# Slot order of the transposed-probability evacuations on the vector and scalar engines, and the softmax reciprocal split into a narrow reciprocal and a broadcast copy

A Trainium2 kernel in raw Bass, reviewed for correctness before it was run.

## The reference

~~~python
import numpy as np
import jax
import jax.numpy as jnp
def _softmax(x, axis=-1):
    return jax.nn.softmax(x, axis=axis)
def _gelu(x):
    return jax.nn.gelu(x, approximate=True)
def _silu(x):
    return jax.nn.silu(x)
def _sigmoid(x):
    return jax.nn.sigmoid(x)
def _layernorm(x, axis=-1, eps=1e-05):
    m = jnp.mean(x, axis=axis, keepdims=True)
    v = jnp.var(x, axis=axis, keepdims=True)
    return (x - m) / jnp.sqrt(v + eps)
def _scatter_add(tgt, idx, src, axis=0):
    return tgt.at[idx].add(src)
def _segment_sum(src, seg, n):
    return jax.ops.segment_sum(src, seg, n)
kernel_name = 'mk_seq_preln_d1_jaxref_r2_c3366b'
def setup_inputs(seed: int=0):
    np.random.seed(seed)
    _w = jnp.asarray
    def _L0_attn_setup():
        import jax, jax.numpy as jnp
        import numpy as np
        RSQRT2 = 2 ** (-0.5)
        B, S, D_IN = (2, 2048, 512)
        H, D_HEAD = (8, 64)
        QK_DIM = H * D_HEAD
        V_DIM = H * D_HEAD
        OUT_DIM = D_IN
        LN_EPS = 1e-05
        def _layernorm(y, gamma, beta):
            mu = jnp.mean(y, axis=-1, keepdims=True)
            var = jnp.mean(jnp.square(y - mu), axis=-1, keepdims=True)
            return (y - mu) * jax.lax.rsqrt(var + LN_EPS) * gamma + beta
        key = jax.random.key(seed)
        ks = jax.random.split(key, 8)
        def lecun(k, fan_in, shape):
            return jax.random.normal(k, shape, dtype=jnp.float32) * (1.0 / np.sqrt(fan_in))
        return {'x': jax.random.normal(ks[0], (B, S, D_IN), dtype=jnp.float32), 'W_qk': lecun(ks[1], D_IN, (D_IN, 2 * QK_DIM)), 'b_qk': jnp.zeros((2 * QK_DIM,), jnp.float32), 'W_v': lecun(ks[2], D_IN, (D_IN, V_DIM)), 'b_v': jnp.zeros((V_DIM,), jnp.float32), 'W_out': lecun(ks[3], V_DIM, (V_DIM, OUT_DIM)), 'b_out': jnp.zeros((OUT_DIM,), jnp.float32), 'ln_gamma': jnp.ones((OUT_DIM,), jnp.float32), 'ln_beta': jnp.zeros((OUT_DIM,), jnp.float32)}
    _L0_attn_in = _L0_attn_setup()
    def _L0_ffn_setup():
        import jax, jax.numpy as jnp
        import numpy as np
        DIM = 512
        def _reference_tuple_inner(x, W_r, W_k, W_v, mu_r, mu_k):
            B, T, C = x.shape
            x_prev = jnp.concatenate([jnp.zeros((B, 1, C), x.dtype), x[:, :-1, :]], axis=1)
            xr = mu_r * x + (1.0 - mu_r) * x_prev
            xk = mu_k * x + (1.0 - mu_k) * x_prev
            r = jax.nn.sigmoid(jnp.einsum('btc,dc->btd', xr, W_r))
            k = jnp.einsum('btc,dc->btd', xk, W_k)
            k_act = jnp.square(jax.nn.relu(k))
            out = r * jnp.einsum('btc,dc->btd', k_act, W_v)
            new_state = x[:, -1, :]
            return (out, new_state)
        key = jax.random.key(seed)
        ks = jax.random.split(key, 6)
        B, T, C = (8, 1024, DIM)
        x = jax.random.normal(ks[0], (B, T, C), dtype=jnp.float32)
        s = 1.0 / np.sqrt(C)
        W_r = jax.random.uniform(ks[1], (C, C), jnp.float32, -s, s)
        W_k = jax.random.uniform(ks[2], (C, C), jnp.float32, -s, s)
        W_v = jax.random.uniform(ks[3], (C, C), jnp.float32, -s, s)
        mu_r = jax.random.uniform(ks[4], (C,), jnp.float32)
        mu_k = jax.random.uniform(ks[5], (C,), jnp.float32)
        return {'x': x, 'W_r': W_r, 'W_k': W_k, 'W_v': W_v, 'mu_r': mu_r, 'mu_k': mu_k}
    _L0_ffn_in = _L0_ffn_setup()
    _d = {'L0_attn_x': _L0_attn_in['x'], 'L0_attn_W_qk': _L0_attn_in['W_qk'], 'L0_attn_b_qk': _L0_attn_in['b_qk'], 'L0_attn_W_v': _L0_attn_in['W_v'], 'L0_attn_b_v': _L0_attn_in['b_v'], 'L0_attn_W_out': _L0_attn_in['W_out'], 'L0_attn_b_out': _L0_attn_in['b_out'], 'L0_attn_ln_gamma': _L0_attn_in['ln_gamma'], 'L0_attn_ln_beta': _L0_attn_in['ln_beta'], 'L0_ffn_W_r': _L0_ffn_in['W_r'], 'L0_ffn_W_k': _L0_ffn_in['W_k'], 'L0_ffn_W_v': _L0_ffn_in['W_v'], 'L0_ffn_mu_r': _L0_ffn_in['mu_r'], 'L0_ffn_mu_k': _L0_ffn_in['mu_k']}
    _x0 = _d['L0_attn_x']
    _d['L0_attn_x'] = jax.random.normal(jax.random.fold_in(jax.random.key(seed), 1), (8, 1024, 512), dtype=_x0.dtype)
    del _x0
    return _d
def reference(L0_attn_x, L0_attn_W_qk, L0_attn_b_qk, L0_attn_W_v, L0_attn_b_v, L0_attn_W_out, L0_attn_b_out, L0_attn_ln_gamma, L0_attn_ln_beta, L0_ffn_W_r, L0_ffn_W_k, L0_ffn_W_v, L0_ffn_mu_r, L0_ffn_mu_k):
    def _L0_attn_ref(x, W_qk, b_qk, W_v, b_v, W_out, b_out, ln_gamma, ln_beta):
        import jax, jax.numpy as jnp
        import numpy as np
        RSQRT2 = 2 ** (-0.5)
        B, S, D_IN = (2, 2048, 512)
        H, D_HEAD = (8, 64)
        QK_DIM = H * D_HEAD
        V_DIM = H * D_HEAD
        OUT_DIM = D_IN
        LN_EPS = 1e-05
        def _layernorm(y, gamma, beta):
            mu = jnp.mean(y, axis=-1, keepdims=True)
            var = jnp.mean(jnp.square(y - mu), axis=-1, keepdims=True)
            return (y - mu) * jax.lax.rsqrt(var + LN_EPS) * gamma + beta
        b, s, _ = x.shape
        scale = D_HEAD ** (-0.5)
        qk = x @ W_qk + b_qk
        qk = qk.reshape(b, s, H, D_HEAD, 2)
        q, k = (qk[..., 0], qk[..., 1])
        v = (x @ W_v + b_v).reshape(b, s, H, D_HEAD)
        sim = jnp.einsum('bihd,bjhd->bhij', q, k) * scale
        attn = jax.nn.softmax(sim, axis=-1)
        o = jnp.einsum('bhij,bjhd->bihd', attn, v)
        o = o.reshape(b, s, V_DIM)
        y = _layernorm(o @ W_out + b_out, ln_gamma, ln_beta)
        return (y + x) * RSQRT2
    def _L0_ffn_ref(x, W_r, W_k, W_v, mu_r, mu_k):
        import jax, jax.numpy as jnp
        import numpy as np
        DIM = 512
        def _reference_tuple_inner(x, W_r, W_k, W_v, mu_r, mu_k):
            B, T, C = x.shape
            x_prev = jnp.concatenate([jnp.zeros((B, 1, C), x.dtype), x[:, :-1, :]], axis=1)
            xr = mu_r * x + (1.0 - mu_r) * x_prev
            xk = mu_k * x + (1.0 - mu_k) * x_prev
            r = jax.nn.sigmoid(jnp.einsum('btc,dc->btd', xr, W_r))
            k = jnp.einsum('btc,dc->btd', xk, W_k)
            k_act = jnp.square(jax.nn.relu(k))
            out = r * jnp.einsum('btc,dc->btd', k_act, W_v)
            new_state = x[:, -1, :]
            return (out, new_state)
        return _reference_tuple_inner(x, W_r, W_k, W_v, mu_r, mu_k)[0]
    x = L0_attn_x
    x = x + _L0_attn_ref(_layernorm(x, axis=-1), L0_attn_W_qk, L0_attn_b_qk, L0_attn_W_v, L0_attn_b_v, L0_attn_W_out, L0_attn_b_out, L0_attn_ln_gamma, L0_attn_ln_beta)
    x = x + _L0_ffn_ref(_layernorm(x, axis=-1), L0_ffn_W_r, L0_ffn_W_k, L0_ffn_W_v, L0_ffn_mu_r, L0_ffn_mu_k)
    return x
_drawn_inputs = setup_inputs
def setup_inputs(seed=0):
    import zlib
    import numpy as np
    out = dict(_drawn_inputs(seed))
    spreads = {'L0_attn_b_qk': (0.0, 0.493),
     'L0_attn_b_v': (0.0, 0.1),
     'L0_attn_b_out': (0.0, 0.1),
     'L0_attn_ln_gamma': (1.0, 0.2),
     'L0_attn_ln_beta': (0.0, 0.1)}
    factors = {'L0_ffn_W_r': 5.355, 'L0_ffn_mu_r': 8.0}
    for name, (base, spread) in spreads.items():
        noise = np.random.default_rng([zlib.crc32(name.encode()), seed]).standard_normal(out[name].shape)
        drawn = base * np.exp(spread * noise) if base else spread * noise
        out[name] = jnp.asarray(drawn.astype(out[name].dtype))
    for name, factor in factors.items():
        out[name] = (out[name] * factor).astype(out[name].dtype)
    return out
~~~

## The kernel before

This version passed the check below.

Parts that the change does not touch are left out, as marked.

~~~python
from contextlib import ExitStack
import concourse.bass as bass
from concourse import mybir
F32 = mybir.dt.float32
F32R = mybir.dt.float32r
ALU = mybir.AluOpType
ACT = mybir.ActivationFunctionType
AX_X = mybir.AxisListType.X
P = 128
B, T, C = 8, 1024, 512
HEADS, DH = 8, 64
KC = C // P
TT = T // P
HALF = T // 2
SLOTS = HEADS * TT
LAST_SLOT = SLOTS + 6
QUAD = 4
EPS = 1e-5
RSQRT2 = 2.0 ** -0.5
SCALE = DH ** -0.5
def f32(ap):
    return ap.bitcast(F32)
def query_tile(r):
    return r // 2 + (TT // 2) * (r % 2)
def attention_pass(nc, x, w_qk, b_qk, w_v, b_v, o_scratch, ln1_stats, ident):
    with ExitStack() as ctx:
        def sb(name, shape, dt=F32):
            return ctx.enter_context(nc.sbuf_tensor(name, shape, dt))
        def sem(name):
            return ctx.enter_context(nc.semaphore(name))
        wqk_hi = sb("wqk_hi", [P, KC, HEADS, 2, DH], F32R)
        wqk_lo = sb("wqk_lo", [P, KC, HEADS, 2, DH], F32R)
        wv_hi = sb("wv_hi", [P, KC, C], F32R)
        wv_lo = sb("wv_lo", [P, KC, C], F32R)
        bqk = sb("bqk", [P, HEADS])
        bv = sb("bv", [P, C])
        xT_hi = sb("xT_hi", [P, KC, T], F32R)
        xT_lo = sb("xT_lo", [P, KC, T], F32R)
        q_hilo = [sb(f"q_hilo{i}", [P, T], F32R) for i in range(2)]
        k_hihi = [sb(f"k_hihi{i}", [P, T], F32R) for i in range(2)]
        k_lolo = [sb(f"k_lolo{i}", [P, T], F32R) for i in range(2)]
        v = sb("v", [P, TT, C])
        probs = [sb(f"probs{i}", [P, T]) for i in range(3)]
        probsT = sb("probsT", [P, 2, TT, 2, 2 * P])
        neg_max = sb("neg_max", [P, 2, TT])
        row_sum = sb("row_sum", [P, 2, TT])
        inv_wide = sb("inv_wide", [P, 2, TT, DH])
        inv_cols = sb("inv_cols", [P, HALF])
        oT = [sb(f"oT{i}", [P, HALF]) for i in range(2)]
        xb = sb("xb", [P, TT, C])
        xhat = [sb(f"xhat{i}", [P, C]) for i in range(2)]
        bn6 = sb("bn6", [P, TT, 6])
        mean_var = sb("mean_var", [P, TT, 2])
        rstd = sb("rstd", [P, TT])
        neg_half = sb("neg_half", [P, TT])
        eps = sb("eps", [P, TT])
        wqk_raw = probsT[:, 0].rearrange("p a b c -> p (a b c)").rearrange("p (k h d s) -> p k h d s", k=KC, h=HEADS, s=2)
        wv_raw = probsT[:, 1].rearrange("p a b c -> p (a b c)")[:, 0:KC * C].rearrange("p (k n) -> p k n", k=KC)
        ps_scores = [ctx.enter_context(nc.psum_tensor(f"ps_scores{i}", [P, T], F32)) for i in range(2)]
        ps_turnA = ctx.enter_context(nc.psum_tensor("ps_turnA", [P, 4, P], F32))
        ps_turnB = ctx.enter_context(nc.psum_tensor("ps_turnB", [P, 4, P], F32))
        ps_o = ctx.enter_context(nc.psum_tensor("ps_o", [P, HALF], F32))
        ps_misc = ctx.enter_context(nc.psum_tensor("ps_misc", [P, HALF], F32))
        misc4 = ps_misc[:, :].rearrange("p (k n) -> p k n", k=KC)
        w_in = sem("w_in")
        w_split = sem("w_split")
        x_in = [sem(f"x_in{i}") for i in range(4)]
        bn_done = sem("bn_done")
        bn_step = sem("bn_step")
        eps_done = sem("eps_done")
        rstd_done = sem("rstd_done")
        half_set = sem("half_set")
        xhat_done = sem("xhat_done")
        xhatT_done = sem("xhatT_done")
        xT_hi_done = sem("xT_hi_done")
        xT_lo_done = sem("xT_lo_done")
        qk_done = sem("qk_done")
        qk_hi_done = sem("qk_hi_done")
        qk_lo_done = sem("qk_lo_done")
        k_copied = [sem(f"k_copied{i}") for i in range(2)]
        v_done = sem("v_done")
        v_stored = sem("v_stored")
        scores_done = sem("scores_done")
        max_done = sem("max_done")
        exp_done = sem("exp_done")
        turnA_done = sem("turnA_done")
        turnB_done = sem("turnB_done")
        turnA_stored = sem("turnA_stored")
        turnB_stored = sem("turnB_stored")
        pv_done = sem("pv_done")
        inv_done = sem("inv_done")
        inv_turned = sem("inv_turned")
        inv_stored = sem("inv_stored")
        o_done = sem("o_done")
        oT_free = [sem(f"oT_free{i}") for i in range(2)]
        ident_set = sem("ident_set")
        stats_kept = sem("stats_kept")
        x_tiles = x.rearrange("b (t p) c -> b p t c", p=P)
        with nc.Block() as block:
            @block.sync
            def _(sp):
                sp.dma_start(wqk_raw, w_qk.rearrange("(k p) (h d s) -> p k h d s", p=P, h=HEADS, s=2)).then_inc(w_in, 16)
                sp.dma_start(wv_raw, w_v.rearrange("(k p) n -> p k n", p=P)).then_inc(w_in, 16)
                bqk_view = b_qk.rearrange("(h d s) -> s d h", h=HEADS, s=2)
                for s in range(2):
                    sp.dma_start(bqk[s * DH:(s + 1) * DH, :], bqk_view[s], allow_slow_non_contiguous=True).then_inc(w_in, 16)
                sp.dma_start(bv[:, :], b_v.rearrange("(o n) -> o n", o=1).broadcast_to([P, C])).then_inc(w_in, 16)
                def load_x(b, i):
                    sp.dma_start(xb[:, 2 * i:2 * i + 2, :], x_tiles[b][:, 2 * i:2 * i + 2, :]).then_inc(x_in[i], 16)
                def copy_k(b, h):
                    sp.wait_ge(qk_lo_done, 16 * b + 2 * h + 2)
                    sp.dma_start(f32(k_hihi[h % 2][0:DH, :]), f32(k_hihi[h % 2][DH:P, :])).then_inc(k_copied[h % 2], 16)
                    sp.dma_start(f32(k_lolo[h % 2][0:DH, :]), f32(k_lolo[h % 2][DH:P, :])).then_inc(k_copied[h % 2], 16)
                def store_o(b, h):
                    sp.wait_ge(o_done, 8 * b + h + 1)
                    for half in range(2):
                        sp.dma_start(o_scratch[b][half, h, :, :],
                                     oT[h % 2][half * DH:(half + 1) * DH, :]).then_inc(oT_free[h % 2], 16)
                for i in range(4):
                    load_x(0, i)
                copy_k(0, 0)
                def entry(b, last):
                    for h in range(HEADS + 1):
                        if h == 0 and not last:
                            sp.wait_ge(xhat_done, 8 * b + 8)
                        if h < 4 and not last:
                            load_x(b + 1, h)
                        if h < HEADS - 1:
                            copy_k(b, h + 1)
                        if h == HEADS and not last:
                            copy_k(b + 1, 0)
                        if h >= 1:
                            store_o(b, h - 1)
                with sp.Fori(0, B - 1) as b:
                    entry(b, False)
                entry(B - 1, True)
                for i in range(2):
                    sp.wait_ge(oT_free[i], 16 + 128 * B)
            @block.gpsimd
            def _(pool):
                pool.memset(ident[:, :], 0.0).then_inc(ident_set, 1)
                pool.wait_ge(ident_set, 1)
                pool.affine_select(out=ident[:, :], in_=ident[:, :], compare_op=ALU.not_equal, fill=1.0, base=0,
                                   pattern=[[-1, P]], channel_multiplier=1).then_inc(ident_set, 1)
                pool.memset(neg_half[:, :], -0.5).then_inc(half_set, 1)
                pool.memset(eps[:, :], EPS).then_inc(half_set, 1)
                pool.wait_ge(half_set, 2)
                def rstd_of(b):
                    pool.wait_ge(bn_done, b + 1)
                    pool.tensor_tensor(rstd[:, :], mean_var[:, :, 1], eps[:, :], ALU.add).then_inc(eps_done, 1)
                    pool.wait_ge(eps_done, b + 1)
                    pool.tensor_tensor(rstd[:, :], rstd[:, :], neg_half[:, :], ALU.pow).then_inc(rstd_done, 1)
                rstd_of(0)
                with pool.Fori(0, B - 1) as b:
                    rstd_of(b + 1)
            @block.vector
            def _(dve):
                for i in range(2):
                    dve.memset(oT[i][:, :], 0.0).then_inc(oT_free[i], 16)
                dve.wait_ge(w_in, 80)
                steps = 0
                for kc in range(KC):
                    for s, scale in enumerate((SCALE, 1.0)):
                        raw = wqk_raw[:, kc, :, :, s]
                        dve.tensor_scalar(wqk_hi[:, kc, :, s, :], raw, scale, None, ALU.mult).then_inc(w_split, 1)
                        steps += 1
                        dve.wait_ge(w_split, steps)
                        dve.scalar_tensor_tensor(wqk_lo[:, kc, :, s, :], raw, scale, f32(wqk_hi[:, kc, :, s, :]),
                                                 ALU.mult, ALU.subtract).then_inc(w_split, 1)
                        steps += 1
                dve.tensor_copy(wv_hi[:, :, :], wv_raw).then_inc(w_split, 1)
                dve.tensor_scalar(bqk[0:DH, :], bqk[0:DH, :], SCALE, None, ALU.mult).then_inc(w_split, 1)
                dve.wait_ge(w_split, steps + 2)
                dve.tensor_tensor(wv_lo[:, :, :], wv_raw, f32(wv_hi[:, :, :]), ALU.subtract).then_inc(w_split, 1)
                def stats(b, t):
                    dve.wait_ge(x_in[t // 2], 16 * b + 16)
                    dve.bn_stats(bn6[:, t, :], xb[:, t, :]).then_inc(bn_step, 1)
                def aggregate():
                    for t in range(TT):
                        ins = dve.bn_aggr(mean_var[:, t, :], bn6[:, t, :])
                    ins.then_inc(bn_done, 1)
                def keep_stats(b):
                    dve.wait_ge(rstd_done, b + 1)
                    dve.tensor_copy(ln1_stats[:, bass.ds(b * TT, TT), 0], mean_var[:, :, 0])
                    dve.tensor_copy(ln1_stats[:, bass.ds(b * TT, TT), 1], rstd[:, :]).then_inc(stats_kept, 1)
                def normalise(b, t):
                    if t >= 2:
                        dve.wait_ge(xhatT_done, 8 * b + t - 1)
                    dve.tensor_scalar(xhat[t % 2][:, :], xb[:, t, :], mean_var[:, t, 0:1], rstd[:, t:t + 1],
                                      ALU.subtract, ALU.mult).then_inc(xhat_done, 1)
                def store_xT_lo(b, t):
                    dve.wait_ge(xT_hi_done, 8 * b + t + 1)
                    cols = slice(t * P, (t + 1) * P)
                    dve.tensor_tensor(xT_lo[:, :, cols], misc4, f32(xT_hi[:, :, cols]),
                                      ALU.subtract).then_inc(xT_lo_done, 1)
                def store_qk_lo(b, h, half):
                    dve.wait_ge(qk_hi_done, 16 * b + 2 * h + half + 1)
                    cols = slice(half * HALF, (half + 1) * HALF)
                    i = h % 2
                    dve.scalar_tensor_tensor(q_hilo[i][DH:P, cols], ps_misc[0:DH, :], bqk[0:DH, h:h + 1],
                                             f32(q_hilo[i][0:DH, cols]), ALU.add, ALU.subtract)
                    dve.scalar_tensor_tensor(k_lolo[i][DH:P, cols], ps_misc[DH:P, :], bqk[DH:P, h:h + 1],
                                             f32(k_hihi[i][DH:P, cols]), ALU.add, ALU.subtract).then_inc(qk_lo_done, 1)
                for t in range(TT):
                    stats(0, t)
                dve.wait_ge(bn_step, TT)
                aggregate()
                keep_stats(0)
                for t in range(TT):
                    normalise(0, t)
                    if t >= 1:
                        store_xT_lo(0, t - 1)
                store_xT_lo(0, TT - 1)
                for half in range(2):
                    store_qk_lo(0, 0, half)
                def entry(b, last):
                    for t in range(TT):
                        dve.wait_ge(v_done, 8 * b + t + 1)
                        dve.tensor_tensor(v[:, t, :], ps_scores[t // 2 % 2][:, t % 2 * HALF:(t % 2 + 1) * HALF],
                                          bv[:, :], ALU.add).then_inc(v_stored, 1)
                    for n in range(LAST_SLOT + 1):
                        h, r = n // TT, n % TT
                        if r == 6 and h >= 1:
                            dve.wait_ge(pv_done, 8 * b + h)
                            dve.wait_ge(inv_stored, 8 * b + h)
                            dve.wait_ge(oT_free[(h - 1) % 2], 128 * b + 16 + 32 * ((h - 1) // 2))
                            dve.tensor_tensor(oT[(h - 1) % 2][:, :], ps_o[:, :], inv_cols[:, :],
                                              ALU.mult).then_inc(o_done, 1)
                        if n == 6 * TT and not last:
                            dve.wait_ge(bn_step, 8 * b + 16)
                        if n < SLOTS:
                            dve.wait_ge(scores_done, 64 * b + n + 1)
                            dve.tensor_reduce(neg_max[:, h % 2, r:r + 1], ps_scores[n % 2][:, :], AX_X, ALU.max,
                                              negate=True).then_inc(max_done, 1)
                        if r == 1 and h >= 1:
                            dve.wait_ge(exp_done, 64 * b + 8 * h)
                            dve.reciprocal(inv_wide[:, (h - 1) % 2, :, :],
                                           row_sum[:, (h - 1) % 2, :].unsqueeze(2).broadcast_to([P, TT, DH])).then_inc(inv_done, 1)
                        if r in (2, 5) and h < HEADS - 1:
                            store_qk_lo(b, h + 1, r // 3)
                        if r in (2, 5) and h == HEADS and not last:
                            store_qk_lo(b + 1, 0, r // 3)
                        if not last:
                            if h == 5:
                                stats(b + 1, r)
                            if h == 6 and r == 0:
                                aggregate()
                            if h == 6 and r == 5:
                                keep_stats(b + 1)
                            if h == 6 and r >= 6:
                                normalise(b + 1, r - 6)
                            if 57 <= n <= 64:
                                store_xT_lo(b + 1, n - 57)
                            if 57 <= n <= 62:
                                normalise(b + 1, n - 55)
                        if 2 <= n < SLOTS + 2:
                            m = n - 2
                            dve.wait_ge(turnB_done, 64 * b + m + 1)
                            dve.tensor_copy(probsT[:, m // QUAD % 2, 4:8, m % 2, m % QUAD // 2 * P:(m % QUAD // 2 + 1) * P],
                                            ps_turnB[:, :, :]).then_inc(turnB_stored, 1)
                with dve.Fori(0, B - 1) as b:
                    entry(b, False)
                entry(B - 1, True)
            @block.scalar
            def _(act):
                def store_xT_hi(b, t):
                    act.wait_ge(xhatT_done, 8 * b + t + 1)
                    act.activation(xT_hi[:, :, t * P:(t + 1) * P], misc4, ACT.Copy).then_inc(xT_hi_done, 1)
                def store_qk_hi(b, h, half):
                    act.wait_ge(qk_done, 16 * b + 2 * h + half + 1)
                    cols = slice(half * HALF, (half + 1) * HALF)
                    i = h % 2
                    act.activation(q_hilo[i][0:DH, cols], ps_misc[0:DH, :], ACT.Identity, bias=bqk[0:DH, h:h + 1])
                    act.activation(k_hihi[i][DH:P, cols], ps_misc[DH:P, :], ACT.Identity,
                                   bias=bqk[DH:P, h:h + 1]).then_inc(qk_hi_done, 1)
                for t in range(TT):
                    store_xT_hi(0, t)
                for half in range(2):
                    store_qk_hi(0, 0, half)
                def entry(b, last):
                    for n in range(LAST_SLOT + 1):
                        h, r = n // TT, n % TT
                        if 1 <= n <= SLOTS:
                            m = n - 1
                            act.wait_ge(max_done, 64 * b + m + 1)
                            if m >= 3:
                                act.wait_ge(turnB_done, 64 * b + m - 2)
                            act.activation(probs[m % 3][:, :], ps_scores[m % 2][:, :], ACT.Exp,
                                           bias=neg_max[:, m // TT % 2, m % TT:m % TT + 1],
                                           accum_out=row_sum[:, m // TT % 2, m % TT:m % TT + 1]).then_inc(exp_done, 1)
                        if r in (2, 5) and h < HEADS - 1:
                            store_qk_hi(b, h + 1, r // 3)
                        if r in (2, 5) and h == HEADS and not last:
                            store_qk_hi(b + 1, 0, r // 3)
                        if r == 3 and h >= 1:
                            act.wait_ge(inv_turned, 8 * b + h)
                            if h >= 2:
                                act.wait_ge(o_done, 8 * b + h - 1)
                            act.activation(inv_cols[:, :], ps_misc[:, :], ACT.Copy).then_inc(inv_stored, 1)
                        if not last and 57 <= n <= 64:
                            store_xT_hi(b + 1, n - 57)
                        if 2 <= n < SLOTS + 2:
                            m = n - 2
                            act.wait_ge(turnA_done, 64 * b + m + 1)
                            act.activation(probsT[:, m // QUAD % 2, 0:4, m % 2, m % QUAD // 2 * P:(m % QUAD // 2 + 1) * P],
                                           ps_turnA[:, :, :], ACT.Copy).then_inc(turnA_stored, 1)
                with act.Fori(0, B - 1) as b:
                    entry(b, False)
                entry(B - 1, True)
            @block.tensor
            def _(pe):
                def turn_xhat(b, t):
                    pe.wait_ge(xhat_done, 8 * b + t + 1)
                    for k in range(KC):
                        ins = pe.transpose(misc4[:, k, :], xhat[t % 2][:, k * P:(k + 1) * P], ident[:, :])
                    ins.then_inc(xhatT_done, 1)
                def project_qk(b, h, half, parts):
                    cols = slice(half * HALF, (half + 1) * HALF)
                    prods = [(w, xt, kc) for kc in range(KC) for w, xt in ((wqk_lo, xT_hi), (wqk_hi, xT_lo), (wqk_hi, xT_hi))]
                    for part in parts:
                        for n in range(6 * part, 6 * part + 6):
                            w, xt, kc = prods[n]
                            ins = pe.matmul(ps_misc[:, :], w[:, kc, h, :, :].rearrange("p s d -> p (s d)"), xt[:, kc, cols],
                                            start=(n == 0), stop=(n == 11))
                    if 1 in parts:
                        ins.then_inc(qk_done, 1)
                def misc_free_of_qk(b, h, half):
                    pe.wait_ge(qk_hi_done, 16 * b + 2 * h + half + 1)
                    pe.wait_ge(qk_lo_done, 16 * b + 2 * h + half + 1)
                def misc_free_of_xhat(b, t):
                    pe.wait_ge(xT_hi_done, 8 * b + t + 1)
                    pe.wait_ge(xT_lo_done, 8 * b + t + 1)
                pe.wait_ge(ident_set, 2)
                for t in range(TT):
                    if t >= 1:
                        misc_free_of_xhat(0, t - 1)
                    turn_xhat(0, t)
                misc_free_of_xhat(0, TT - 1)
                pe.wait_ge(w_split, 4 * KC + 3)
                project_qk(0, 0, 0, (0, 1))
                misc_free_of_qk(0, 0, 0)
                project_qk(0, 0, 1, (0, 1))
                def scores(b, n):
                    h, r = n // TT, n % TT
                    if r == 0:
                        pe.wait_ge(qk_lo_done, 16 * b + 2 * h + 2)
                        pe.wait_ge(k_copied[h % 2], 128 * b + 32 * (h // 2) + 32)
                    if n >= 2:
                        pe.wait_ge(exp_done, 64 * b + n - 1)
                    tile = slice(query_tile(r) * P, (query_tile(r) + 1) * P)
                    for half in range(2):
                        cols = slice(half * HALF, (half + 1) * HALF)
                        for i, k in enumerate((k_lolo, k_hihi)):
                            ins = pe.matmul(ps_scores[n % 2][:, cols], q_hilo[h % 2][:, tile], k[h % 2][:, cols],
                                            start=(i == 0), stop=(i == 1))
                    ins.then_inc(scores_done, 1)
                def turn_probs(b, m):
                    pe.wait_ge(exp_done, 64 * b + m + 1)
                    for ps, first, stored, done in ((ps_turnA, 0, turnA_stored, turnA_done),
                                                    (ps_turnB, 4, turnB_stored, turnB_done)):
                        if m >= 1:
                            pe.wait_ge(stored, 64 * b + m)
                        for j in range(4):
                            ins = pe.transpose(ps[:, j, :], probs[m % 3][:, (first + j) * P:(first + j + 1) * P], ident[:, :])
                        ins.then_inc(done, 1)
                def p_at_v(b, quad, part):
                    h, q2 = quad // 2, quad % 2
                    if part == 0:
                        pe.wait_ge(turnA_stored, 64 * b + QUAD * quad + QUAD)
                        pe.wait_ge(turnB_stored, 64 * b + QUAD * quad + QUAD)
                        if q2 == 0 and h >= 1:
                            pe.wait_ge(o_done, 8 * b + h)
                    for jt in (2 * part, 2 * part + 1):
                        for half in range(2):
                            ins = pe.matmul(ps_o[half * DH:(half + 1) * DH, q2 * 2 * P:(q2 + 1) * 2 * P],
                                            v[:, jt, h * DH:(h + 1) * DH], probsT[:, quad % 2, jt, half, :],
                                            start=(jt == 0), stop=(jt == TT - 1))
                    if part == 3 and q2 == 1:
                        ins.then_inc(pv_done, 1)
                def spread_inv(b, h):
                    pe.wait_ge(inv_done, 8 * b + h + 1)
                    for m in range(4):
                        cols = inv_wide[:, h % 2, 2 * m:2 * m + 2, :].rearrange("p r d -> p (r d)")
                        ins = pe.transpose(ps_misc[:, m * P:(m + 1) * P], cols, ident[:, :])
                    ins.then_inc(inv_turned, 1)
                def entry(b, last):
                    for t in range(TT):
                        if t >= 4:
                            pe.wait_ge(v_stored, 8 * b + t - 3)
                        out = ps_scores[t // 2 % 2][:, t % 2 * HALF:(t % 2 + 1) * HALF]
                        prods = [(xt, w, kc) for kc in range(KC) for xt, w in ((xT_lo, wv_hi), (xT_hi, wv_lo), (xT_hi, wv_hi))]
                        for i, (xt, w, kc) in enumerate(prods):
                            ins = pe.matmul(out, xt[:, kc, t * P:(t + 1) * P], w[:, kc, :], start=(i == 0), stop=(i == 11))
                        ins.then_inc(v_done, 1)
                    pe.wait_ge(v_stored, 8 * b + TT)
                    for n in range(LAST_SLOT):
                        h, r = n // TT, n % TT
                        if n < SLOTS:
                            scores(b, n)
                        if 2 <= n < SLOTS + 2:
                            turn_probs(b, n - 2)
                        if n >= 6:
                            p_at_v(b, (n - 6) // QUAD, (n - 6) % QUAD)
                        if r == 2 and h >= 1:
                            if h == HEADS - 1 and not last:
                                misc_free_of_xhat(b + 1, 1)
                            elif h < HEADS - 1:
                                misc_free_of_qk(b, h + 1, 0)
                            elif not last:
                                misc_free_of_qk(b + 1, 0, 0)
                            spread_inv(b, h - 1)
                        if h < HEADS - 1 or (h == HEADS and not last):
                            nb, nh = (b, h + 1) if h < HEADS - 1 else (b + 1, 0)
                            if r == 0:
                                if h < HEADS - 1:
                                    misc_free_of_qk(b, h, 1)
                                else:
                                    misc_free_of_xhat(b + 1, TT - 1)
                                project_qk(nb, nh, 0, (0,))
                            if r == 1:
                                project_qk(nb, nh, 0, (1,))
                            if r == 3:
                                misc_free_of_qk(nb, nh, 0)
                                if h >= 1:
                                    pe.wait_ge(inv_stored, 8 * b + h)
                                project_qk(nb, nh, 1, (0,))
                            if r == 4:
                                project_qk(nb, nh, 1, (1,))
                        if h == HEADS - 1 and not last:
                            if r == 0:
                                misc_free_of_qk(b, h, 1)
                            else:
                                misc_free_of_xhat(b + 1, r - 1)
                            if r == 2:
                                pe.wait_ge(inv_stored, 8 * b + h)
                            turn_xhat(b + 1, r)
                with pe.Fori(0, B - 1) as b:
                    entry(b, False)
                entry(B - 1, True)
def mix_pass(nc, x, o_scratch, w_out, b_out, gamma, beta, w_r, w_k, w_v, mu_r, mu_k, out, ln1_stats, ident):
    with ExitStack() as ctx:
        def sb(name, shape, dt=F32):
            return ctx.enter_context(nc.sbuf_tensor(name, shape, dt))
        def sem(name):
            return ctx.enter_context(nc.semaphore(name))
        CHUNK = T // 2
        NT = CHUNK // P
        CHUNKS = B * 2
        NAMES = ("out", "r", "k", "v")
        hi = {n: sb(f"mix_w{n}_hi", [P, KC, C], F32R) for n in NAMES}
        lo = {n: sb(f"mix_w{n}_lo", [P, KC, C], F32R) for n in NAMES}
        gam = sb("gam", [P, C])
        bet = sb("bet", [P, C])
        bo = sb("bo", [P, C])
        mu = {"k": sb("mu_k", [P, KC]), "r": sb("mu_r", [P, KC])}
        mu1 = {"k": sb("mu1_k", [P, KC]), "r": sb("mu1_r", [P, KC])}
        neg_half = sb("neg_half2", [P, NT])
        eps = sb("eps2", [P, NT])
        st1 = sb("st1", [P, NT, 2])
        xs = sb("xs", [P, NT, 2])
        o_raw = sb("o_raw", [P, KC, CHUNK])
        o_hi = sb("o_hi", [P, KC, CHUNK], F32R)
        o_lo = sb("o_lo", [P, KC, CHUNK], F32R)
        xc = sb("xc", [P, NT, C])
        y = sb("y", [P, NT, C])
        x2 = [sb(f"x2_{i}", [P, NT, C]) for i in range(2)]
        bn6 = sb("bn6b", [P, NT, 6])
        mv_y = sb("mv_y", [P, NT, 2])
        mv_2 = sb("mv_2", [P, NT, 2])
        rstd_y = sb("rstd_y", [P, NT])
        rstd_2 = sb("rstd_2", [P, NT])
        lnT = sb("lnT", [P, KC, CHUNK + 1])
        mixed = sb("mixed", [P, KC, CHUNK])
        m_hi = {n: sb(f"m{n}_hi", [P, KC, CHUNK], F32R) for n in "kr"}
        m_lo = {n: sb(f"m{n}_lo", [P, KC, CHUNK], F32R) for n in "kr"}
        relu = sb("relu", [P, 2, CHUNK])
        act_hi = sb("act_hi", [P, KC, CHUNK], F32R)
        act_lo = sb("act_lo", [P, KC, CHUNK], F32R)
        gate = sb("gate", [P, NT, C])
        raw = {"out": o_raw, "r": mixed, "k": y, "v": gate}
        bank = [ctx.enter_context(nc.psum_tensor(f"bank{i}", [P, C], F32)) for i in range(8)]
        ps_y, ps_k, ps_r, ps_v = bank[0:2], bank[2:4], bank[4:6], bank[6:8]
        w_in = [sem(f"wc_in{i}") for i in range(5)]
        small_set = sem("small_set")
        w_turned = sem("w_turned")
        w_hi_done = sem("w_hi_done")
        w_lo_done = sem("w_lo_done")
        wo_split = sem("wo_split")
        o_in = sem("o_in")
        x_in = sem("xc_in")
        o_hi_done = sem("o_hi_done")
        o_lo_done = sem("o_lo_done")
        y_done = sem("y_done")
        y_stored = sem("y_stored")
        bn_step = sem("bn_step2")
# ... lines 496 to 529 left out
        def spread(vec):
            return vec.rearrange("(o n) -> o n", o=1).broadcast_to([P, C])
        def over_steps(eng, step):
            step(0, 0, True, False)
# ... lines 534 to 538 left out
        with nc.Block() as block:
# ... lines 540 to 702 left out
            def _(act):
                for i, n in enumerate(("r", "k", "v")):
                    for kc in range(KC):
                        u = KC * i + kc
                        act.wait_ge(w_turned, u + 1)
                        act.activation(hi[n][:, kc, :], bank[u % 8][:, :], ACT.Copy).then_inc(w_hi_done, 1)
                def split_o(g):
                    act.wait_ge(o_in, 16 * g + 16)
                    act.activation(o_hi[:, :, :], o_raw[:, :, :], ACT.Copy).then_inc(o_hi_done, 1)
                def mix_before(g, n, kc):
                    act.activation(mixed[:, kc, :], lnT[:, kc, 0:CHUNK], ACT.Copy,
                                   scale=mu1[n][:, kc:kc + 1]).then_inc(before_done[n], 1)
                def mix_hi(g, n, kc):
                    act.wait_ge(mixed_done[n], 4 * g + kc + 1)
                    act.activation(m_hi[n][:, kc, :], mixed[:, kc, :], ACT.Copy).then_inc(m_hi_done[n], 1)
                act.wait_ge(wo_split, 2)
                split_o(0)
                def step(g, par, first, second):
# ... lines 721 to 742 left out
                    if first:
                        for t in range(NT):
# ... lines 745 to 747 left out
                            act.activation(lnT[:, :, 1 + t * P:1 + (t + 1) * P],
                                           ps_y[t % 2][:, :].rearrange("p (k n) -> p k n", k=KC),
                                           ACT.Copy).then_inc(lnT_done, 1)
                        act.wait_ge(lnT_done, 4 * g + 4)
                        for kc in range(KC):
# ... lines 753 to 820 left out
def seq_preln_block(nc, x, w_qk, b_qk, w_v, b_v, w_out, b_out, gamma, beta, w_r, w_k, w_v2, mu_r, mu_k, out):
    with ExitStack() as ctx:
        ident = ctx.enter_context(nc.sbuf_tensor("ident", [P, P], F32))
        ln1_stats = ctx.enter_context(nc.sbuf_tensor("ln1_stats", [P, B * TT, 2], F32))
        o_scratch = nc.dram_tensor("o_scratch", [B, 2, HEADS, DH, HALF], F32, kind="Internal").ap()
        attention_pass(nc, x, w_qk, b_qk, w_v, b_v, o_scratch, ln1_stats, ident)
        mix_pass(nc, x, o_scratch, w_out, b_out, gamma, beta, w_r, w_k, w_v2, mu_r, mu_k, out, ln1_stats, ident)
_INS = ["L0_attn_x", "L0_attn_W_qk", "L0_attn_b_qk", "L0_attn_W_v", "L0_attn_b_v", "L0_attn_W_out", "L0_attn_b_out",
        "L0_attn_ln_gamma", "L0_attn_ln_beta", "L0_ffn_W_r", "L0_ffn_W_k", "L0_ffn_W_v", "L0_ffn_mu_r", "L0_ffn_mu_k"]
def kernel(**inputs):
# ... lines 831 to 836 left out
    for name in _INS:
        a = _np.ascontiguousarray(inputs[name])
        arrays[f"in_{name}_dram"] = a
        args.append(nc.dram_tensor(f"in_{name}_dram", a.shape, _mybir.dt.from_np(a.dtype), kind="ExternalInput").ap())
    args.append(nc.dram_tensor("out_dram", [B, T, C], F32, kind="ExternalOutput").ap())
# ... lines 842 to 845 left out
~~~

## The change

The change moves the copies out of `ps_turnA` (scalar engine) and `ps_turnB` (vector engine) to directly after the exp and the row maximum of each slot, so that PE gets its transpose banks back sooner and the less urgent work follows. It also computes the softmax reciprocal on 8 row sums per partition instead of 512 broadcast values. The result goes into a new `row_inv`, which a cheap `tensor_copy` then spreads into `inv_wide`, with `recip_done` ordering the two steps. PE's program and the arithmetic stay as they were.

~~~diff
--- before.py
+++ after.py
@@ -43,8 +43,9 @@
         probs = [sb(f"probs{i}", [P, T]) for i in range(3)]
         probsT = sb("probsT", [P, 2, TT, 2, 2 * P])
         neg_max = sb("neg_max", [P, 2, TT])
         row_sum = sb("row_sum", [P, 2, TT])
+        row_inv = sb("row_inv", [P, 2, TT])
         inv_wide = sb("inv_wide", [P, 2, TT, DH])
         inv_cols = sb("inv_cols", [P, HALF])
         oT = [sb(f"oT{i}", [P, HALF]) for i in range(2)]
         xb = sb("xb", [P, TT, C])
@@ -87,8 +88,9 @@
         turnB_done = sem("turnB_done")
         turnA_stored = sem("turnA_stored")
         turnB_stored = sem("turnB_stored")
         pv_done = sem("pv_done")
+        recip_done = sem("recip_done")
         inv_done = sem("inv_done")
         inv_turned = sem("inv_turned")
         inv_stored = sem("inv_stored")
         o_done = sem("o_done")
@@ -231,12 +233,19 @@
                         if n < SLOTS:
                             dve.wait_ge(scores_done, 64 * b + n + 1)
                             dve.tensor_reduce(neg_max[:, h % 2, r:r + 1], ps_scores[n % 2][:, :], AX_X, ALU.max,
                                               negate=True).then_inc(max_done, 1)
+                        if 2 <= n < SLOTS + 2:
+                            m = n - 2
+                            dve.wait_ge(turnB_done, 64 * b + m + 1)
+                            dve.tensor_copy(probsT[:, m // QUAD % 2, 4:8, m % 2, m % QUAD // 2 * P:(m % QUAD // 2 + 1) * P],
+                                            ps_turnB[:, :, :]).then_inc(turnB_stored, 1)
                         if r == 1 and h >= 1:
                             dve.wait_ge(exp_done, 64 * b + 8 * h)
-                            dve.reciprocal(inv_wide[:, (h - 1) % 2, :, :],
-                                           row_sum[:, (h - 1) % 2, :].unsqueeze(2).broadcast_to([P, TT, DH])).then_inc(inv_done, 1)
+                            dve.reciprocal(row_inv[:, (h - 1) % 2, :], row_sum[:, (h - 1) % 2, :]).then_inc(recip_done, 1)
+                            dve.wait_ge(recip_done, 8 * b + h)
+                            dve.tensor_copy(inv_wide[:, (h - 1) % 2, :, :],
+                                            row_inv[:, (h - 1) % 2, :].unsqueeze(2).broadcast_to([P, TT, DH])).then_inc(inv_done, 1)
                         if r in (2, 5) and h < HEADS - 1:
                             store_qk_lo(b, h + 1, r // 3)
                         if r in (2, 5) and h == HEADS and not last:
                             store_qk_lo(b + 1, 0, r // 3)
@@ -252,13 +261,8 @@
                             if 57 <= n <= 64:
                                 store_xT_lo(b + 1, n - 57)
                             if 57 <= n <= 62:
                                 normalise(b + 1, n - 55)
-                        if 2 <= n < SLOTS + 2:
-                            m = n - 2
-                            dve.wait_ge(turnB_done, 64 * b + m + 1)
-                            dve.tensor_copy(probsT[:, m // QUAD % 2, 4:8, m % 2, m % QUAD // 2 * P:(m % QUAD // 2 + 1) * P],
-                                            ps_turnB[:, :, :]).then_inc(turnB_stored, 1)
                 with dve.Fori(0, B - 1) as b:
                     entry(b, False)
                 entry(B - 1, True)
             @block.scalar
@@ -287,8 +291,13 @@
                                 act.wait_ge(turnB_done, 64 * b + m - 2)
                             act.activation(probs[m % 3][:, :], ps_scores[m % 2][:, :], ACT.Exp,
                                            bias=neg_max[:, m // TT % 2, m % TT:m % TT + 1],
                                            accum_out=row_sum[:, m // TT % 2, m % TT:m % TT + 1]).then_inc(exp_done, 1)
+                        if 2 <= n < SLOTS + 2:
+                            m = n - 2
+                            act.wait_ge(turnA_done, 64 * b + m + 1)
+                            act.activation(probsT[:, m // QUAD % 2, 0:4, m % 2, m % QUAD // 2 * P:(m % QUAD // 2 + 1) * P],
+                                           ps_turnA[:, :, :], ACT.Copy).then_inc(turnA_stored, 1)
                         if r in (2, 5) and h < HEADS - 1:
                             store_qk_hi(b, h + 1, r // 3)
                         if r in (2, 5) and h == HEADS and not last:
                             store_qk_hi(b + 1, 0, r // 3)
@@ -298,13 +307,8 @@
                                 act.wait_ge(o_done, 8 * b + h - 1)
                             act.activation(inv_cols[:, :], ps_misc[:, :], ACT.Copy).then_inc(inv_stored, 1)
                         if not last and 57 <= n <= 64:
                             store_xT_hi(b + 1, n - 57)
-                        if 2 <= n < SLOTS + 2:
-                            m = n - 2
-                            act.wait_ge(turnA_done, 64 * b + m + 1)
-                            act.activation(probsT[:, m // QUAD % 2, 0:4, m % 2, m % QUAD // 2 * P:(m % QUAD // 2 + 1) * P],
-                                           ps_turnA[:, :, :], ACT.Copy).then_inc(turnA_stored, 1)
                 with act.Fori(0, B - 1) as b:
                     entry(b, False)
                 entry(B - 1, True)
             @block.tensor
~~~

## The check

The check is the build for the chip, then a run in the instruction-level simulator with its race detector on. The run must end, and the outputs must be finite and agree with the reference within bounds. The ways it can end:

A. it passes
B. a data race: two accesses to the same memory (SBUF, PSUM or DRAM) that nothing orders, a PSUM bank conflict among them
C. a semaphore race: a wait that different increments can meet, or an increment or clear that is not ordered with a wait and can change what the wait sees
D. deadlock or hang: instructions wait on each other for ever, whether the build finds the cycle, the simulator stops, or the run times out
E. NaN or inf turns up in an output or on the way
F. wrong values: finite, but they differ from the reference by more than the check allows
G. a read of memory that was never written or still holds another tile's data, or an access out of bounds
H. the build refuses the kernel: no space, an operand or instruction that the hardware rules do not allow, or a check of the builder such as low-precision accumulation
I. the chip stops the program with an error

## The review, before the run

The riskiest part is the new order inside an ACT slot. A wait that used to come last, `act.wait_ge(turnA_done, 64 * b + m + 1)`, now precedes `store_qk_hi`, the `inv_cols` copy and `store_xT_hi`. Any PE wait on one of those three must come after the `turn_probs` that ACT now needs first.

**Same-slot waits: safe.**
- At r=2, PE issues `turn_probs(b, n - 2)` before `misc_free_of_qk(b, h + 1, 0)`. ACT slot n can therefore drain `ps_turnA` and then run `store_qk_hi`.
- At r=3 for h from 1 to 6, PE issues `turn_probs` and only then `pe.wait_ge(inv_stored, 8 * b + h)`. ACT reaches `inv_cols` in the same slot.
- At r=0, PE waits for stores made at r=5 of the head before.
- In slots 57 to 64, `misc_free_of_xhat(b + 1, r - 1)` needs `store_xT_hi(b + 1, n - 57)`. That store is in the same ACT slot, and PE has already issued that slot's transposes.

**Head 7 with `not last`: not safe.** Here PE has a wait that looks one slot ahead:
`if r == 2: pe.wait_ge(inv_stored, 8 * b + h)`.
Take b=0, n=58, so h=7 and r=2.
- PE slot 58 runs `scores(58)`, `turn_probs(56)` (`turnA_done` becomes 57), `p_at_v` and `spread_inv(b, 6)` (`inv_turned` becomes 7). It then waits for `inv_stored` >= 7.
- ACT raises `inv_stored` once per head h >= 1, at r=3. The seventh increment therefore belongs to ACT slot 59.
- ACT slot 59 runs exp for m=58. Its needs are met: `max_done` 59 follows from `scores(58)`, and `turnB_done` 56 has passed.
- ACT then meets the moved block with m=57 and waits for `turnA_done` >= 58.
- Only `turn_probs(57)` gives that count, and it is in PE slot 59, behind PE's wait for `inv_stored`.

PE waits for ACT's `inv_cols` copy, and ACT waits for PE's next transpose. In the old order slot 59 ran `inv_cols` before the `turnA_done` wait, so the cycle did not exist. No PE line was changed to match. The first trip of `Fori(0, B - 1)` takes this path.

**DVE order.** The moved `turnB_done` wait asks for PE slot n's `turn_probs`. No PE wait ahead of it asks for DVE work later than that point. DVE adds no cycle of its own, but it stalls in slot 59 too: after the reduce for `scores(59)`, or before it, since PE never issues those scores.

**Reciprocal.** `recip_done` rises 8 times per batch (h=1 to 8), and the wait is for `8 * b + h`. That is exact over all trips. The same-engine read after write needs this wait; the Trainium skill's VectorE page says that the pipeline drain alone does not make it safe. `row_inv` alternates on `(h - 1) % 2`. Its reuse two heads later follows waits on `inv_stored`, which depend on the earlier `inv_done`. `inv_wide` is protected in the same way.

**Buffers.**
- `probsT`: rewriting quad Q from m=4Q+8 waits for PE slot 4Q+10, after part 3 of quad Q in slot 4Q+9.
- `ps_turnA` and `ps_turnB`: PE still waits for `stored` of the previous m.
- `ps_misc`: DVE still reads only after `qk_hi_done` or `xT_hi_done`, so the two readers do not collide in the bank.
- `probs[m % 3]`: the `turnB_done` guard is unchanged.

**Space, shapes, numerics.** `row_inv` adds 64 bytes per partition to about 198 KiB, under the roughly 208 KiB usable. The copy broadcasts [P, 8] to [P, 8, 64], which fits `inv_wide`. The values equal those of the wide reciprocal.

The place that deserves the least trust is PE's r=2 wait on `inv_stored` in head 7, against ACT slot 59.

Chances: A 3%, B 2%, C 1%, D 91%, E 0.5%, F 1%, G 0.5%, H 0.5%, I 0.5%.
Forecast: D.

## The result

The version deadlocked.

~~~text
DeadlockException: Deadlock detected!
simulate(): machine quiescent with 10 timeline(s) still parked — deadlock:
  core 0 I-1007: parked on SemWait { wait: SyncWait { sync_type: semaphore, id: 122, ant_name: Some("scores_done"), wait_mode: sem_ge_reg, wait_value: None, wait_reg: Some("DVE_tmp_1004") }, receive_overhead_ns: 7 }
  core 0 I-1009: parked on DeviceAcquire { device: Engine { engine: DVE, component: WAIT_STAGE }, role: OTHER, parts: DeviceParts { mask: 65535, mode: 0 } }
  core 0 I-1011: parked on DeviceAcquire { device: Engine { engine: DVE, component: WAIT_STAGE }, role: OTHER, parts: DeviceParts { mask: 65535, mode: 0 } }
  core 0 I-2027: parked on SemWait { wait: SyncWait { sync_type: semaphore, id: 125, ant_name: Some("turnA_done"), wait_mode: sem_ge_reg, wait_value: None, wait_reg: Some("Activation_tmp_2010") }, receive_overhead_ns: 8 }
  core 0 I-2029: parked on DeviceAcquire { device: Engine { engine: Activation, component: WAIT_STAGE }, role: OTHER, parts: DeviceParts { mask: 65535, mode: 0 } }
  core 0 I-313: parked on SemWait { wait: SyncWait { sync_type: semaphore, id: 106, ant_name: Some("bn_done"), wait_mode: sem_ge_reg, wait_value: None, wait_reg: Some("Pool_tmp_310") }, receive_overhead_ns: 35 }
  core 0 I-315: parked on DeviceAcquire { device: Engine { engine: Pool, component: WAIT_STAGE }, role: OTHER, parts: DeviceParts { mask: 65535, mode: 0 } }
  core 0 I-316: parked on DeviceAcquire { device: Engine { engine: Pool, component: WAIT_STAGE }, role: OTHER, parts: DeviceParts { mask: 65535, mode: 0 } }
  core 0 I-4320: parked on SemWait { wait: SyncWait { sync_type: semaphore, id: 133, ant_name: Some("inv_stored"), wait_mode: sem_ge_reg, wait_value: None, wait_reg: Some("PE_tmp_4309") }, receive_overhead_ns: 12 }
  core 0 I-8658: parked on SemWait { wait: SyncWait { sync_type: semaphore, id: 134, ant_name: Some("o_done"), wait_mode: sem_ge_reg, wait_value: None, wait_reg: Some("SP_tmp_211") }, receive_overhead_ns: 0 }
  Core 0: PE waits for ACT, ACT waits for PE.
  The program has branches, so an instruction said to be still to come may never run.
  Core 0: PE is stuck at I-4320 (RegisterAlu, just before kernel.py:319): inv_stored (Sem133) is 6 and must be >= 7. ACT I-1599 (Activation, kernel.py:308) adds 1 on each pass of its loop, and ACT is stuck in that loop at I-2027; 15 more instructions would add to it.
[cut]
~~~

## The repair

A later version passed the same check. Against the failing version:

~~~diff
--- before.py
+++ after.py
@@ -8,18 +8,19 @@
 AX_X = mybir.AxisListType.X
 P = 128
 B, T, C = 8, 1024, 512
 HEADS, DH = 8, 64
 KC = C // P
 TT = T // P
 HALF = T // 2
 SLOTS = HEADS * TT
 LAST_SLOT = SLOTS + 6
+XHAT_TURNS = [56, 57, 59, 60, 61, 62, 63, 64]
 QUAD = 4
 EPS = 1e-5
 RSQRT2 = 2.0 ** -0.5
 SCALE = DH ** -0.5
 def f32(ap):
     return ap.bitcast(F32)
 def query_tile(r):
     return r // 2 + (TT // 2) * (r % 2)
 def attention_pass(nc, x, w_qk, b_qk, w_v, b_v, o_scratch, ln1_stats, ident):
@@ -252,22 +253,23 @@
                         if not last:
                             if h == 5:
                                 stats(b + 1, r)
                             if h == 6 and r == 0:
                                 aggregate()
                             if h == 6 and r == 5:
                                 keep_stats(b + 1)
                             if h == 6 and r >= 6:
                                 normalise(b + 1, r - 6)
-                            if 57 <= n <= 64:
-                                store_xT_lo(b + 1, n - 57)
-                            if 57 <= n <= 62:
-                                normalise(b + 1, n - 55)
+                            if n - 1 in XHAT_TURNS:
+                                t = XHAT_TURNS.index(n - 1)
+                                store_xT_lo(b + 1, t)
+                                if t + 2 < TT:
+                                    normalise(b + 1, t + 2)
                 with dve.Fori(0, B - 1) as b:
                     entry(b, False)
                 entry(B - 1, True)
             @block.scalar
             def _(act):
                 def store_xT_hi(b, t):
                     act.wait_ge(xhatT_done, 8 * b + t + 1)
                     act.activation(xT_hi[:, :, t * P:(t + 1) * P], misc4, ACT.Copy).then_inc(xT_hi_done, 1)
                 def store_qk_hi(b, h, half):
@@ -286,34 +288,34 @@
                         h, r = n // TT, n % TT
                         if 1 <= n <= SLOTS:
                             m = n - 1
                             act.wait_ge(max_done, 64 * b + m + 1)
                             if m >= 3:
                                 act.wait_ge(turnB_done, 64 * b + m - 2)
                             act.activation(probs[m % 3][:, :], ps_scores[m % 2][:, :], ACT.Exp,
                                            bias=neg_max[:, m // TT % 2, m % TT:m % TT + 1],
                                            accum_out=row_sum[:, m // TT % 2, m % TT:m % TT + 1]).then_inc(exp_done, 1)
+                        if r == 3 and h >= 1:
+                            act.wait_ge(inv_turned, 8 * b + h)
+                            if h >= 2:
+                                act.wait_ge(o_done, 8 * b + h - 1)
+                            act.activation(inv_cols[:, :], ps_misc[:, :], ACT.Copy).then_inc(inv_stored, 1)
                         if 2 <= n < SLOTS + 2:
                             m = n - 2
                             act.wait_ge(turnA_done, 64 * b + m + 1)
                             act.activation(probsT[:, m // QUAD % 2, 0:4, m % 2, m % QUAD // 2 * P:(m % QUAD // 2 + 1) * P],
                                            ps_turnA[:, :, :], ACT.Copy).then_inc(turnA_stored, 1)
                         if r in (2, 5) and h < HEADS - 1:
                             store_qk_hi(b, h + 1, r // 3)
                         if r in (2, 5) and h == HEADS and not last:
                             store_qk_hi(b + 1, 0, r // 3)
-                        if r == 3 and h >= 1:
-                            act.wait_ge(inv_turned, 8 * b + h)
-                            if h >= 2:
-                                act.wait_ge(o_done, 8 * b + h - 1)
-                            act.activation(inv_cols[:, :], ps_misc[:, :], ACT.Copy).then_inc(inv_stored, 1)
-                        if not last and 57 <= n <= 64:
-                            store_xT_hi(b + 1, n - 57)
+                        if not last and n - 1 in XHAT_TURNS:
+                            store_xT_hi(b + 1, XHAT_TURNS.index(n - 1))
                 with act.Fori(0, B - 1) as b:
                     entry(b, False)
                 entry(B - 1, True)
             @block.tensor
             def _(pe):
                 def turn_xhat(b, t):
                     pe.wait_ge(xhat_done, 8 * b + t + 1)
                     for k in range(KC):
                         ins = pe.transpose(misc4[:, k, :], xhat[t % 2][:, k * P:(k + 1) * P], ident[:, :])
@@ -407,43 +409,49 @@
                             p_at_v(b, (n - 6) // QUAD, (n - 6) % QUAD)
                         if r == 2 and h >= 1:
                             if h == HEADS - 1 and not last:
                                 misc_free_of_xhat(b + 1, 1)
                             elif h < HEADS - 1:
                                 misc_free_of_qk(b, h + 1, 0)
                             elif not last:
                                 misc_free_of_qk(b + 1, 0, 0)
                             spread_inv(b, h - 1)
-                        if h < HEADS - 1 or (h == HEADS and not last):
-                            nb, nh = (b, h + 1) if h < HEADS - 1 else (b + 1, 0)
+                        if h < HEADS - 1:
                             if r == 0:
-                                if h < HEADS - 1:
-                                    misc_free_of_qk(b, h, 1)
-                                else:
-                                    misc_free_of_xhat(b + 1, TT - 1)
-                                project_qk(nb, nh, 0, (0,))
+                                misc_free_of_qk(b, h, 1)
+                                project_qk(b, h + 1, 0, (0,))
                             if r == 1:
-                                project_qk(nb, nh, 0, (1,))
+                                project_qk(b, h + 1, 0, (1,))
                             if r == 3:
-                                misc_free_of_qk(nb, nh, 0)
+                                misc_free_of_qk(b, h + 1, 0)
                                 if h >= 1:
                                     pe.wait_ge(inv_stored, 8 * b + h)
-                                project_qk(nb, nh, 1, (0,))
+                                project_qk(b, h + 1, 1, (0,))
                             if r == 4:
-                                project_qk(nb, nh, 1, (1,))
-                        if h == HEADS - 1 and not last:
-                            if r == 0:
+                                project_qk(b, h + 1, 1, (1,))
+                        if not last and n in XHAT_TURNS:
+                            t = XHAT_TURNS.index(n)
+                            if t == 0:
                                 misc_free_of_qk(b, h, 1)
                             else:
-                                misc_free_of_xhat(b + 1, r - 1)
-                            if r == 2:
+                                misc_free_of_xhat(b + 1, t - 1)
+                            if t == 2:
                                 pe.wait_ge(inv_stored, 8 * b + h)
-                            turn_xhat(b + 1, r)
+                            turn_xhat(b + 1, t)
+                        if h == HEADS and not last:
+                            if r == 1:
+                                misc_free_of_xhat(b + 1, TT - 1)
+                                project_qk(b + 1, 0, 0, (0, 1))
+                            if r == 3:
+                                pe.wait_ge(inv_stored, 8 * b + h)
+                                project_qk(b + 1, 0, 1, (0,))
+                            if r == 4:
+                                project_qk(b + 1, 0, 1, (1,))
                 with pe.Fori(0, B - 1) as b:
                     entry(b, False)
                 entry(B - 1, True)
 def mix_pass(nc, x, o_scratch, w_out, b_out, gamma, beta, w_r, w_k, w_v, mu_r, mu_k, out, ln1_stats, ident):
     with ExitStack() as ctx:
         def sb(name, shape, dt=F32):
             return ctx.enter_context(nc.sbuf_tensor(name, shape, dt))
         def sem(name):
             return ctx.enter_context(nc.semaphore(name))
~~~

## Which parts matter

Each of these was run through the same check:

- only the part of the repair at lines 17 to 17 (from `QUAD = 4`) of the failing version: deadlocked, as before
- only the part of the repair at lines 295 to 295 (from `if 2 <= n < SLOTS + 2:`) of the failing version: failed with a data race ("PsumBankConflict: PSUM bank conflict (core 0): Activation READ(ps_misc) and the earlier PE WRITE(ps_misc) both use PSUM bank 7, partitions 0-31, and nothing orders them: the earlier instruction is PE instruction #350 and engine Activation is only synchronized with PE instructions through #336. Two engines may not access one 2048-byte PSUM bank within the same 32-partition quadrant at the same time, reads included and whether or not their bytes overlap (here partitions 0-127 on PE and 0-127 on Activation): the bank is one single-ported RAM per partition a")
- the repair without its part at lines 261 to 264 (from `if 57 <= n <= 64:`) of the failing version: passed the check
- the repair without its part at lines 295 to 295 (from `if 2 <= n < SLOTS + 2:`) of the failing version: deadlocked, as before
- the repair without its part at lines 304 to 310 (from `if r == 3 and h >= 1:`) of the failing version: failed with a data race ("PsumBankConflict: PSUM bank conflict (core 0): Activation READ(ps_misc) and the earlier PE WRITE(ps_misc) both use PSUM bank 7, partitions 0-31, and nothing orders them: the earlier instruction is PE instruction #350 and engine Activation is only synchronized with PE instructions through #336. Two engines may not access one 2048-byte PSUM bank within the same 32-partition quadrant at the same time, reads included and whether or not their bytes overlap (here partitions 0-127 on PE and 0-127 on Activation): the bank is one single-ported RAM per partition a")
- the repair without its part at lines 416 to 440 (from `if h < HEADS - 1 or (h == HEADS and not last):`) of the failing version: deadlocked, as before

## Why

**The fault.** The change moved `act.wait_ge(turnA_done, 64 * b + m + 1)` ahead of the `inv_cols` copy in ACT's slot. PE still waits, in head 7 of every batch but the last, one slot before ACT makes that copy:

`if r == 2: pe.wait_ge(inv_stored, 8 * b + h)`.

The tool reports `inv_stored (Sem133) is 6 and must be >= 7`. With h=7 this gives b=0, so PE stands in slot n=58.

**PE in code order, slot 58.** `scores(58)` comes first, then `turn_probs(56)` (`turnA_done` becomes 57), `p_at_v` and `spread_inv(0, 6)` (`inv_turned` becomes 7). Next are `misc_free_of_xhat(1, 1)`, which also stands before `spread_inv`, and the `inv_stored` wait for 7. `turn_probs(57)` comes later, in slot 59.

**ACT in code order.** The copy that makes `inv_stored` 7 is at r=3 of head 7, which is slot 59. There ACT runs the exp for m=58, then waits for `turnA_done` >= 58 (m=57), and only then copies `inv_cols`. That count of 58 comes from `turn_probs(57)`.

So PE waits for a copy that lies behind ACT's wait, and ACT waits for transposes that lie behind PE's wait. The version before made the copy ahead of that wait in slot 59, so the cycle did not exist. The parked waits on `scores_done`, `bn_done` and `o_done` fit engines that starve behind this pair; DVE wants `scores(59)`, which PE never issues.

**What the repair does.** Two of its changes bear on the cycle.
- ACT: `inv_cols` goes back ahead of the `turnA_done` wait (inserted at line 295, the old copy removed at 304 to 310).
- PE: `XHAT_TURNS` skips slot 58, so the `inv_stored` wait moves to slot 59, behind `turn_probs(57)`.

By the code, either change breaks the cycle. They cure it, since a real ordering changes.

**What the runs decide.**
- Line 17 alone only defines a constant; it deadlocked.
- The DVE part (261 to 264) is not needed: the repair passed without it.
- Line 295 alone, and the repair without 304 to 310, leave two `inv_cols` copies per head. The first raises `inv_stored` and frees PE to write `ps_misc` while the second still reads it. This matches the `PsumBankConflict`.
- Without 295 there is no `inv_cols` copy left, so nothing raises `inv_stored`. That deadlock does not show that the new position was needed.
- Without 416 to 440, the old PE waits in slot 59 for `store_xT_hi(b + 1, 2)`. The new ACT makes that store in slot 60, behind a `turnA_done` wait for `turn_probs(58)`, which is PE slot 60. By the code this is a second cycle, caused by mixing the two schedules; its message is not printed.

**Not part of the fault.** `row_inv`, `recip_done` and the moved `turnB` copy remain in the version that passed. So does the `turnA` copy ahead of `store_qk_hi` and `store_xT_hi`. The merged `project_qk(b + 1, 0, 0, (0, 1))` only follows from the later end of the xhat turns.

**Not settled.** No run tests either cure alone. The smallest repair the code supports is to move only the `inv_cols` block ahead of the `turnA` block and remove it from its old place, leaving PE, DVE and the xhat schedule alone (not run). Keeping the failing ACT order with PE's later wait and the matching `store_xT_hi` schedule should work too (not run).

## On a chip

It would hang on a chip as well: the cycle is in the kernel's own semaphore waits and needs no particular timing, and the run would end in an execution timeout. This rests on the code and on the Trainium skill's page "Debugging Trainium Hangs", which names an unsatisfiable set of semaphore waits as a cause of kernel hangs; no run on a chip is shown.

## The review in hindsight

The review was right, down to the semaphore values. The deciding step was to list each PE wait on work that now sits behind ACT's moved wait, and to ask in which slot that work is done. The `inv_stored` wait at r=2 of head 7 was the only one that looked a slot ahead. The counts 6 and 7 in the tool's message, and ACT parked on `turnA_done`, confirm it.

There are two small flaws. The sentence that DVE stalls "after the reduce for `scores(59)`, or before it" leaves open what the code settles: `dve.wait_ge(scores_done, 64 * b + n + 1)` stands before the reduce, and PE never issues those scores. The tool shows DVE parked on `scores_done`.

The line about slots 57 to 64 also quotes `misc_free_of_xhat(b + 1, r - 1)` for slot 64. There the head is 8 and the line used is `misc_free_of_xhat(b + 1, TT - 1)`; the conclusion is the same.

## What to carry to other kernels

When a wait is moved earlier in one engine's program, list everything it now stands in front of. For each such item, find the waits on it in the other engines, and check that what the moved wait needs is issued before them. Check special branches with their own slot numbers, since a wait that looks one slot ahead may occur in one head only. When a block is moved, test the insertion and the removal together: here the insertion alone copied twice and raced, and the rest of the repair with the removal but without the insertion left a semaphore that nobody raised.
